# TensorE tick order in the pipelined graph-attention and routing phase

A Trainium2 kernel in raw Bass, reviewed for correctness before it was run.

## The reference

~~~python
import numpy as np
import jax
import jax.numpy as jnp
def _softmax(x, axis=-1):
    return jax.nn.softmax(x, axis=axis)
def _gelu(x):
    return jax.nn.gelu(x, approximate=True)
def _silu(x):
    return jax.nn.silu(x)
def _sigmoid(x):
    return jax.nn.sigmoid(x)
def _layernorm(x, axis=-1, eps=1e-05):
    m = jnp.mean(x, axis=axis, keepdims=True)
    v = jnp.var(x, axis=axis, keepdims=True)
    return (x - m) / jnp.sqrt(v + eps)
def _scatter_add(tgt, idx, src, axis=0):
    return tgt.at[idx].add(src)
def _segment_sum(src, seg, n):
    return jax.ops.segment_sum(src, seg, n)
kernel_name = 'mk_adj_ffn_d1_adj_r2_494dba'
def setup_inputs(seed: int=0):
    np.random.seed(seed)
    _w = jnp.asarray
    def _rec_inputs():
        import jax
        import jax.numpy as jnp
        _gk = jax.random.key(seed)
        x = -0.0002928 + 1 * jax.random.normal(jax.random.fold_in(_gk, 1), (32, 256, 256), jnp.float32)
        _a = jax.random.bernoulli(jax.random.fold_in(_gk, 2), 0.0625, (32, 256, 256))
        adj = _a.astype(jnp.int32)
        return (x, adj)
    x, adj = _rec_inputs()
    def _L0_gnn_setup():
        import jax, jax.numpy as jnp
        import numpy as np
        NEG_SLOPE = 0.2
        key = jax.random.key(seed)
        k1, k2, k3, k4, k5 = jax.random.split(key, 5)
        B, N, H = (8, 512, 256)
        node_features = jax.random.normal(k1, (B, N, H), dtype=jnp.float32)
        adjacency_matrix = jax.random.randint(k2, (B, N, N), 0, 2, dtype=jnp.int32)
        scale = 1.0 / np.sqrt(2 * H)
        attn_w_src = jax.random.uniform(k3, (H,), jnp.float32, -scale, scale)
        attn_w_dst = jax.random.uniform(k4, (H,), jnp.float32, -scale, scale)
        attn_b = jax.random.uniform(k5, (1,), jnp.float32, -scale, scale)
        return {'node_features': node_features, 'adjacency_matrix': adjacency_matrix, 'attn_w_src': attn_w_src, 'attn_w_dst': attn_w_dst, 'attn_b': attn_b}
    _L0_gnn_all = _L0_gnn_setup()
    _L0_gnn_in = {k: v for k, v in _L0_gnn_all.items() if k in ('attn_w_src', 'attn_w_dst', 'attn_b')}
    del _L0_gnn_all
    def _L0_ffn_setup():
        import jax, jax.numpy as jnp
        import numpy as np
        H = 256
        FF = 4 * H
        E = 8
        K = 2
        B, S = (4, 2048)
        key = jax.random.key(seed)
        ks = jax.random.split(key, 4)
        s = 0.02
        return {'x': jax.random.normal(ks[0], (B, S, H), dtype=jnp.float32), 'Wg': jax.random.normal(ks[1], (H, E), dtype=jnp.float32) * s, 'bg': jnp.zeros((E,), dtype=jnp.float32), 'W1': jax.random.normal(ks[2], (E, H, FF), dtype=jnp.float32) * s, 'b1': jnp.zeros((E, FF), dtype=jnp.float32), 'W2': jax.random.normal(ks[3], (E, FF, H), dtype=jnp.float32) * s, 'b2': jnp.zeros((E, H), dtype=jnp.float32)}
    _L0_ffn_all = _L0_ffn_setup()
    _L0_ffn_in = {k: v for k, v in _L0_ffn_all.items() if k in ('Wg', 'bg', 'W1', 'b1', 'W2', 'b2')}
    del _L0_ffn_all
    return {'x': x, 'adj': adj, 'L0_gnn_attn_w_src': _L0_gnn_in['attn_w_src'], 'L0_gnn_attn_w_dst': _L0_gnn_in['attn_w_dst'], 'L0_gnn_attn_b': _L0_gnn_in['attn_b'], 'L0_ffn_Wg': _L0_ffn_in['Wg'], 'L0_ffn_bg': _L0_ffn_in['bg'], 'L0_ffn_W1': _L0_ffn_in['W1'], 'L0_ffn_b1': _L0_ffn_in['b1'], 'L0_ffn_W2': _L0_ffn_in['W2'], 'L0_ffn_b2': _L0_ffn_in['b2']}
def reference(x, adj, L0_gnn_attn_w_src, L0_gnn_attn_w_dst, L0_gnn_attn_b, L0_ffn_Wg, L0_ffn_bg, L0_ffn_W1, L0_ffn_b1, L0_ffn_W2, L0_ffn_b2):
    import jax
    import jax.numpy as jnp
    def _L0_gnn_ref(node_features, adjacency_matrix, attn_w_src, attn_w_dst, attn_b):
        import jax, jax.numpy as jnp
        import numpy as np
        NEG_SLOPE = 0.2
        B, N, H = node_features.shape
        s_src = jnp.einsum('bnh,h->bn', node_features, attn_w_src)
        s_dst = jnp.einsum('bnh,h->bn', node_features, attn_w_dst)
        scores = s_src[:, :, None] + s_dst[:, None, :] + attn_b[0]
        scores = jax.nn.leaky_relu(scores, negative_slope=NEG_SLOPE)
        adj = adjacency_matrix.astype(jnp.float32) + jnp.eye(N, dtype=jnp.float32)[None]
        scores = jnp.where(adj == 0, -jnp.inf, scores)
        attn = jax.nn.softmax(scores, axis=-1)
        return jnp.einsum('bij,bjh->bih', attn, node_features)
    def _L0_ffn_ref(x, Wg, bg, W1, b1, W2, b2):
        import jax, jax.numpy as jnp
        import numpy as np
        H = 256
        FF = 4 * H
        E = 8
        K = 2
        B, S = (4, 2048)
        logits = x @ Wg + bg
        w, idx = jax.lax.top_k(logits, K)
        w = jax.nn.softmax(w, axis=-1)
        h = jax.nn.silu(jnp.einsum('bsh,ehf->ebsf', x, W1) + b1[:, None, None, :])
        y = jnp.einsum('ebsf,efh->ebsh', h, W2) + b2[:, None, None, :]
        comb = jnp.einsum('bske,bsk->ebs', jax.nn.one_hot(idx, E, dtype=x.dtype), w)
        return jnp.einsum('ebsh,ebs->bsh', y, comb)
    x = x + _L0_gnn_ref(_layernorm(x, axis=-1), adj, L0_gnn_attn_w_src, L0_gnn_attn_w_dst, L0_gnn_attn_b)
    x = x + _L0_ffn_ref(_layernorm(x, axis=-1), L0_ffn_Wg, L0_ffn_bg, L0_ffn_W1, L0_ffn_b1, L0_ffn_W2, L0_ffn_b2)
    return x
_drawn_inputs = setup_inputs
def setup_inputs(seed=0):
    import zlib
    import numpy as np
    out = dict(_drawn_inputs(seed))
    spreads = {'L0_ffn_bg': (0.0, 0.1), 'L0_ffn_b1': (0.0, 0.35), 'L0_ffn_b2': (0.0, 0.1)}
    factors = {}
    for name, (base, spread) in spreads.items():
        noise = np.random.default_rng([zlib.crc32(name.encode()), seed]).standard_normal(out[name].shape)
        drawn = base * np.exp(spread * noise) if base else spread * noise
        out[name] = jnp.asarray(drawn.astype(out[name].dtype))
    for name, factor in factors.items():
        out[name] = (out[name] * factor).astype(out[name].dtype)
    return out
~~~

## The kernel before

This version passed the check below.

Parts that the change does not touch are left out, as marked.

~~~python
from contextlib import ExitStack
import concourse.bass as bass
from concourse import mybir
F32 = mybir.dt.float32
F16 = mybir.dt.float16
BF16 = mybir.dt.bfloat16
I32 = mybir.dt.int32
ALU = mybir.AluOpType
ACT = mybir.ActivationFunctionType
AX = mybir.AxisListType
P = 128
GRAPHS = 32
N = 256
H = 256
E = 8
FF = 1024
RB = N // P
KT = H // P
FT = FF // P
TOKENS = GRAPHS * N
TRASH = P
TILE = 256
SUB = TILE // P
TILES = (2 * TOKENS) // TILE + E - 1
REGION = TOKENS + TILE
NULL_BASE = E * REGION
WORDS = H + 4
EPS = 1e-5
SLOPE = 0.2
BIG = 1e30
WSCALE = 256.0
U = 8
BATCH = 4
COLS = BATCH * RB
HALF = KT * FF
STAGES = 46
# ... lines 37 to 52 left out
def build_gat_moe(nc, x, adj, w_src, w_dst, attn_b, w_gate, b_gate, w1, b1, w2, b2, out):
    rows = nc.dram_tensor("expert_rows", [NULL_BASE + TILE, WORDS], F32, kind="Internal").ap()
# ... lines 55 to 60 left out
    with ctx:
        def sb(name, shape, dt):
            return ctx.enter_context(nc.sbuf_tensor(name, shape, dt))[tuple(slice(0, n) for n in shape)]
        def sem(name):
            return ctx.enter_context(nc.semaphore(name))
        ctx.enter_context(nc.allow_non_contiguous_dma(reason="a few small vectors"))
        ctx.enter_context(nc.allow_low_precision(reason="places are whole numbers below 2^24"))
        W = sb("W", [P, E * 4 * HALF], F16)
# ... lines 69 to 168 left out
        bank = [ctx.enter_context(nc.psum_tensor(f"bank{i}", [P, 512], F32)) for i in range(4)]
        o_ps = ctx.enter_context(nc.psum_tensor("o_ps", [P, RB, 512], F32))
        bank += [None, None] + [ctx.enter_context(nc.psum_tensor(f"bank{i}", [P, 512], F32)) for i in (6, 7)]
# ... lines 172 to 247 left out
        CONSTS = 23
        CHOOSE = 13
        PLACE = 12
        PLAN = 18
# ... lines 252 to 259 left out
        SPLIT_STEPS = 2 * ((E - 2 + 1) // 2) + 1
        TURNS = (TILES - SPLIT_STEPS) // 2 - 1
# ... lines 262 to 796 left out
                go_on(peak)
                shifts2(k.back(7))
                go_on(peak)
                copy_logits(k.back(9))
                go_on(choice)
                spread(k.back(2))
                go_on(choice)
                go_on(first_norm)
                go_on(choice)
                go_on(second_norm)
                go_on(choice)
                go_on(first_norm)
                go_on(choice)
                go_on(second_norm)
                go_on(choice)
                mask(k.back(1))
                go_on(choice)
                join(k.back(3))
                for _ in choice:
                    pass
                b = k.back(13)
                if k.o % BATCH == 1 and b.within(GRAPHS):
                    place(b.turn(BATCH), (b.o // BATCH) % 2)
            ticks(dve, tick)
            n = [0]
            def link(ins):
                n[0] += 1
                ins.then_inc(plan_steps, 1)
                dve.wait_ge(plan_steps, n[0])
            def over_tiles(a, width):
                return a.unsqueeze(1).to_broadcast((P, TILES, width))
            link(v.tensor_copy(region_end[:, :], free_at[:, :]))
            link(v.tensor_tensor(tiles_f[:, :], free_at[:, :], coef[:, 0:E], ALU.subtract))
            link(v.tensor_scalar(cnt_i[:, :], tiles_f[:, :], float(TILE - 1), None, ALU.add))
            link(v.tensor_scalar(tiles_i[:, :], cnt_i[:, :], TILE.bit_length() - 1, None, ALU.logical_shift_right))
            link(v.tensor_scalar(tiles_f[:, :], tiles_i[:, :], 1.0, None, ALU.max))
            link(v.tensor_tensor_scan(tile_end[:, :], ones[:, 0:E], tiles_f[:, :], 0.0, ALU.mult, ALU.add))
            link(v.tensor_tensor(tiles_f[:, :], tile_end[:, :], tiles_f[:, :], ALU.subtract))
            link(v.scalar_tensor_tensor(out=coef[:, 0:E], in0=tiles_f[:, :], scalar=-float(TILE), in1=coef[:, 0:E],
                                        op0=ALU.mult, op1=ALU.add))
            link(v.memset(coef[:, E:E + 1], 1e6))
            link(v.tensor_tensor(past[:, :, 0:E], over_tiles(tile_end[:, :], E),
                                 tile_no[:, :].unsqueeze(2).to_broadcast((P, TILES, E)), ALU.is_le))
            link(v.tensor_reduce(tile_e[:, :], past[:, :, 0:E], AX.X, ALU.add))
            link(v.tensor_scalar(tile_rank[:, :], tile_e[:, :], -1.0, float(E), ALU.mult, ALU.add))
            link(v.tensor_scalar(tile_expert[:, :], tile_e[:, :], float(E - 1), None, ALU.min))
            link(v.tensor_tensor(past[:, :, :], over_tiles(expert_no[:, :], E + 1),
                                 tile_e[:, :].unsqueeze(2).to_broadcast((P, TILES, E + 1)), ALU.is_equal))
            link(v.tensor_tensor(past[:, :, :], past[:, :, :], over_tiles(coef[:, :], E + 1), ALU.mult))
            link(v.tensor_reduce(tile_b[:, :], past[:, :, :], AX.X, ALU.add))
            link(v.scalar_tensor_tensor(out=tile_b[:, :], in0=tile_no[:, :], scalar=float(TILE), in1=tile_b[:, :],
                                        op0=ALU.mult, op1=ALU.add))
            link(v.tensor_scalar(tile_base[:, :], tile_b[:, :], float(NULL_BASE), None, ALU.min))
            assert n[0] == PLAN, n
            def split_lo(q):
                dve.wait_ge(w_hi, q + 1)
                a = w_at(q // 2, 2 * (q % 2))
                v.scalar_tensor_tensor(out=W[:, a + HALF:a + 2 * HALF], in0=stage[q % 2][:, :], scalar=WSCALE,
                                       in1=W[:, a:a + HALF], op0=ALU.mult, op1=ALU.subtract).then_inc(w_lo, 1)
            for q in range(4):
                split_lo(q)
            def x_lo(t):
                if t.within(TILES):
                    dve.wait_ge(xT_hi, t.i + 1)
                    v.tensor_tensor(xTl[t.slot(2)][:, :, :], xT_ps, xTh[t.slot(2)][:, :, :], ALU.subtract)\
                        .then_inc(xT_lo, 1)
            def parts(t):
                if t.within(TILES):
                    hi, lo = hid[t.slot(2)]
                    if t.past(2):
                        dve.wait_ge(y_ready, t.i - 1)
                    for j in range(4):
                        dve.wait_ge(silu_ready, 4 * t.i + j + 1)
                        pair = slice(2 * j, 2 * j + 2)
                        v.tensor_copy(hi[:, pair, :], act[j % 2][:, :, :]).then_inc(parts_steps, 1)
                        dve.wait_ge(parts_steps, 2 * (4 * t.i + j) + 1)
                        v.tensor_tensor(lo[:, pair, :], act[j % 2][:, :, :], hi[:, pair, :], ALU.subtract)\
                            .then_inc(parts_steps, 1)
            def sum_up(t):
                if t.within(TILES):
                    e = dve.value_load(tile_expert[0:1, bass.ds(t.i, 1)], min_val=0, max_val=E - 1)
                    dve.wait_ge(y_ready, t.i + 1)
                    if t.past(2):
                        dve.wait_ge(yout_ready, 2 * (t.i - 1))
                    v.scalar_tensor_tensor(out=ysum[t.slot(2)][:, :, :], in0=y_ps[t.slot(2)], scalar=1.0 / WSCALE,
                                           in1=b2_sb[:, bass.ds(e, 1), :].to_broadcast((P, SUB, H)),
                                           op0=ALU.mult, op1=ALU.add).then_inc(ysum_ready, 1)
            def weights(t):
                if t.within(TILES):
                    r = xr[t.slot(2)]
                    dve.wait_ge(xr_in[t.slot(2)], 16 * (t.turn(2) + 1))
                    if t.past(1):
                        dve.wait_ge(weight_steps, 2 * t.i)
                    v.scalar_tensor_tensor(out=place_q[:, :], in0=r[:, :, H + 3], scalar=tile_rank[:, bass.ds(t.i, 1)],
                                           in1=r[:, :, H + 2], op0=ALU.is_equal, op1=ALU.mult)\
                        .then_inc(weight_steps, 1)
                    dve.wait_ge(weight_steps, 2 * t.i + 1)
                    if t.past(2):
                        dve.wait_ge(yout_ready, 2 * (t.i - 1))
                    v.tensor_tensor(place_w[t.slot(2)][:, :], place_q[:, :], r[:, :, H + 1], ALU.add)\
                        .then_inc(weight_steps, 1)
            x_lo(At(2, 0, 0))
            def step(t):
                sum_up(t.back(2))
                parts(t)
                x_lo(t.back(-1))
                weights(t)
                if isinstance(t.i, int) and t.i < E - 2:
                    split_lo(2 * (t.i + 2))
                    split_lo(2 * (t.i + 2) + 1)
            steps(dve, step)
        @block.tensor
        def _(pe):
            mm, tp = nc.tensor.matmul, nc.tensor.transpose
            pe.wait_ge(const_steps, CONSTS)
            pe.wait_ge(vectors_in, 16 * 8)
            tp(b1T_ps, b1_rows[:, :], ident[0:E * FT, 0:E * FT]).then_inc(b1_turned, 1)
            def turn_nf(g):
                if g.within(GRAPHS):
                    pe.wait_ge(nf_ready, 2 * (g.i + 1))
                    if g.past(1):
                        pe.wait_ge(nfT_copied, g.i)
                    for r in range(RB):
                        for k in range(KT):
                            ins = tp(nfT_ps[:, k, r * P:(r + 1) * P], nf[g.slot(4)][:, r, k * P:(k + 1) * P],
                                     ident[:, :])
                    ins.then_inc(nfT_ready, 1)
            def attend(g):
                if g.within(GRAPHS):
                    pe.wait_ge(probsT_ready, g.i + 1)
                    if g.past(1):
                        pe.wait_ge(x2_steps, 3 * g.i)
                    for r in range(RB):
                        for j in range(RB):
                            ins = mm(o_ps[:, r, 0:H + 1], probsT[g.slot(2)][:, j, r * P:(r + 1) * P],
                                     nf[g.slot(4)][:, j, 0:H + 1], start=(j == 0), stop=(j == RB - 1))
                    ins.then_inc(attn_ready, 1)
            def node_scores(g):
                if g.within(GRAPHS):
                    pe.wait_ge(nfT_copied, g.i + 1)
                    if g.past(1):
                        pe.wait_ge(ad_copied, g.i)
                    if g.past(8):
                        pe.wait_ge(logits_copied, g.i - 7)
                    for r in range(RB):
                        for k in range(KT):
                            ins = mm(ad_ps[:, r, :], nfT[g.slot(2)][:, k, r * P:(r + 1) * P], w_sd[:, k, :],
                                     start=(k == 0), stop=(k == KT - 1))
                    ins.then_inc(ad_ready, 1)
            def edge_scores(g):
                if g.within(GRAPHS):
                    pe.wait_ge(diag_ready, g.i + 1)
                    pe.wait_ge(mask_ready, g.i + 1)
                    if g.past(1):
                        pe.wait_ge(exp_ready, 4 * g.i)
                    for j in range(RB):
                        mm(s_ps[:, :, j * P:(j + 1) * P], ones[:, :],
                           diag[g.slot(2)][:, j, :].unsqueeze(1).to_broadcast((P, RB, P)), start=(j == 0), stop=False)
                    mm(s_ps, minus_big[:, :], noedge[g.slot(2)], start=False, stop=True).then_inc(scores_ready, 1)
            def turn_probs(g):
                if g.within(GRAPHS):
                    pe.wait_ge(probs_ready, g.i + 1)
                    if g.past(1):
                        pe.wait_ge(probsT_ready, g.i)
                    for r in range(RB):
                        for j in range(RB):
                            ins = tp(probsT_ps[:, j, r * P:(r + 1) * P], e1[g.slot(2)][:, r, j * P:(j + 1) * P],
                                     ident[:, :])
                    ins.then_inc(probs_turned, 1)
            def turn_xn(g):
                if g.within(GRAPHS):
                    pe.wait_ge(xn_ready, 2 * (g.i + 1))
                    if g.past(1):
                        pe.wait_ge(xnT_copied, g.i)
                    for r in range(RB):
                        for k in range(KT):
                            ins = tp(xnT_ps[:, k, r * P:(r + 1) * P],
                                     rowbuf[:, RB * g.slot(8) + r, k * P:(k + 1) * P], ident[:, :])
                    ins.then_inc(xnT_ready, 1)
            def gate_logits(g):
                if g.within(GRAPHS):
                    pe.wait_ge(xnT_copied, g.i + 1)
                    pe.wait_ge(ad_copied, capped(g.i + 8, GRAPHS))
                    if g.past(1):
                        pe.wait_ge(logits_copied, g.i)
                    for r in range(RB):
                        for k in range(KT):
                            ins = mm(lg_ps[:, r, :], xnT[g.slot(2)][:, k, r * P:(r + 1) * P], wg_sb[:, k, :],
                                     start=(k == 0), stop=(k == KT - 1))
                    ins.then_inc(logits_ready, 1)
            def count(b):
                pe.wait_ge(choose_steps, CHOOSE * (b + 1))
                mm(pre_ps, before[:, :], sel[:, :, :], start=True, stop=False)
                for c in range(COLS - 1):
                    mm(pre_ps[:, c + 1:COLS, :], ones_bf[:, :],
                       sel[:, c:c + 1, :].to_broadcast((P, COLS - 1 - c, E)), start=False, stop=(c == COLS - 2))
                for c in range(COLS):
                    ins = mm(tot_ps, ones_bf[:, :], sel[:, c, :], start=(c == 0), stop=(c == COLS - 1))
                ins.then_inc(prefix_ready, 1)
            def tick(k):
                node_scores(k.back(2))
                turn_probs(k.back(4))
                turn_xn(k.back(8))
                gate_logits(k.back(9))
                attend(k.back(5))
                turn_nf(k.back(1))
                edge_scores(k.back(2))
                b = k.back(13)
                if k.o % BATCH == 1 and b.within(GRAPHS):
                    count(b.turn(BATCH))
            ticks(pe, tick)
            def turn_x(t):
                if t.within(TILES):
                    pe.wait_ge(xr_in[t.slot(2)], 16 * (t.turn(2) + 1))
                    if t.past(1):
                        pe.wait_ge(xT_lo, t.i)
                    for s in range(SUB):
                        for k in range(KT):
                            ins = tp(xT_ps[:, k, s * P:(s + 1) * P], xr[t.slot(2)][:, s, k * P:(k + 1) * P],
                                     ident[:, :])
                    ins.then_inc(xT_ready, 1)
            def hidden(t):
                if t.within(TILES):
                    e = pe.value_load(tile_expert[0:1, bass.ds(t.i, 1)], min_val=0, max_val=E - 1)
                    pe.wait_ge(xT_lo, t.i + 1)
                    if isinstance(t.i, int) and t.i < E:
                        pe.wait_ge(w_lo, 2 * (t.i + 1))
                    for j in range(4):
                        if t.past(1):
                            pe.wait_ge(silu_ready, 4 * (t.i - 1) + j + 1)
                        settle(pe, "pe")
                        for f in (2 * j, 2 * j + 1):
                            n = 0
                            for k in range(KT):
                                for part, xT in ((0, xTh), (0, xTl), (1, xTh)):
                                    at = (part * HALF + k * FF + f * P)
                                    ins = mm(h_ps[j][:, f % 2, :], W[:, bass.ds(e * (4 * HALF) + at, P)],
                                             xT[t.slot(2)][:, k, :], start=(n == 0), stop=(n == 5))
                                    n += 1
                        ins.then_inc(hidden_ready, 1)
            def result(t):
                if t.within(TILES):
                    e = pe.value_load(tile_expert[0:1, bass.ds(t.i, 1)], min_val=0, max_val=E - 1)
                    hi, lo = hid[t.slot(2)]
                    pe.wait_ge(parts_steps, 8 * (t.i + 1))
                    if t.past(2):
                        pe.wait_ge(ysum_ready, t.i - 1)
                    for s in range(SUB):
                        n = 0
                        for f in range(FT):
                            for src, part in ((hi, 2), (lo, 2), (hi, 3)):
                                at = part * HALF + f * H
                                ins = mm(y_ps[t.slot(2)][:, s, :], src[:, f, s * P:(s + 1) * P],
                                         W[:, bass.ds(e * (4 * HALF) + at, H)], start=(n == 0), stop=(n == 3 * FT - 1))
                                n += 1
                    ins.then_inc(y_ready, 1)
            pe.wait_ge(plan_steps, PLAN)
            turn_x(At(2, 0, 0))
            def step(t):
                hidden(t)
                turn_x(t.back(-1))
                result(t.back(1))
            steps(pe, step)
_INS = ["x", "adj", "L0_gnn_attn_w_src", "L0_gnn_attn_w_dst", "L0_gnn_attn_b", "L0_ffn_Wg", "L0_ffn_bg",
        "L0_ffn_W1", "L0_ffn_b1", "L0_ffn_W2", "L0_ffn_b2"]
def kernel(**inputs):
    import numpy as _np
    import concourse.bacc as _bacc
    from concourse import mybir as _mybir
    from concourse.bass_utils import run_bass_kernel_spmd as _run
    nc = _bacc.Bacc("TRN2", target_bir_lowering=False, num_devices=1)
    arrays, args = {}, []
    for name in _INS:
        a = _np.ascontiguousarray(inputs[name])
        arrays[f"in_{name}_dram"] = a
        args.append(nc.dram_tensor(f"in_{name}_dram", a.shape, _mybir.dt.from_np(a.dtype), kind="ExternalInput").ap())
    out = nc.dram_tensor("out_0_dram", (TOKENS + TRASH, H), F32, kind="ExternalOutput").ap()
    build_gat_moe(nc, *args, out)
    r = _run(nc, [arrays], core_ids=[0])
    return r.results[0]["out_0_dram"][:TOKENS].reshape(GRAPHS, N, H)
~~~

## The change

The attention and gating phase is a software pipeline in which every engine runs one tick per graph, with each stage at a fixed lag. The change rearranges TensorE's share of the tick. The turn of the probabilities comes first, and the batch prefix count moves up behind the node scores. The edge scores are issued before the gate logits, and the turn of the next normalised features goes last. The aim is to issue matmuls in an order closer to when their inputs arrive, so that TensorE idles less and the softmax chain starts earlier.

~~~diff
--- before.py
+++ after.py
@@ -993,18 +993,18 @@
                 for c in range(COLS):
                     ins = mm(tot_ps, ones_bf[:, :], sel[:, c, :], start=(c == 0), stop=(c == COLS - 1))
                 ins.then_inc(prefix_ready, 1)
             def tick(k):
+                turn_probs(k.back(4))
                 node_scores(k.back(2))
-                turn_probs(k.back(4))
-                turn_xn(k.back(8))
-                gate_logits(k.back(9))
-                attend(k.back(5))
-                turn_nf(k.back(1))
-                edge_scores(k.back(2))
                 b = k.back(13)
                 if k.o % BATCH == 1 and b.within(GRAPHS):
                     count(b.turn(BATCH))
+                turn_xn(k.back(8))
+                attend(k.back(5))
+                edge_scores(k.back(2))
+                gate_logits(k.back(9))
+                turn_nf(k.back(1))
             ticks(pe, tick)
             def turn_x(t):
                 if t.within(TILES):
                     pe.wait_ge(xr_in[t.slot(2)], 16 * (t.turn(2) + 1))
~~~

## The check

The check is the build for the chip, then a run in the instruction-level simulator with its race detector on. The run must end, and the outputs must be finite and agree with the reference within bounds. The ways it can end:

A. it passes
B. a data race: two accesses to the same memory (SBUF, PSUM or DRAM) that nothing orders, a PSUM bank conflict among them
C. a semaphore race: a wait that different increments can meet, or an increment or clear that is not ordered with a wait and can change what the wait sees
D. deadlock or hang: instructions wait on each other for ever, whether the build finds the cycle, the simulator stops, or the run times out
E. NaN or inf turns up in an output or on the way
F. wrong values: finite, but they differ from the reference by more than the check allows
G. a read of memory that was never written or still holds another tile's data, or an access out of bounds
H. the build refuses the kernel: no space, an operand or instruction that the hardware rules do not allow, or a check of the builder such as low-precision accumulation
I. the chip stops the program with an error

## The review, before the run

No arithmetic, shape, dtype or semaphore count changes. Only TensorE's program order inside `tick(k)` moves. The risks are therefore wait cycles with the other engines' unchanged orders, and PSUM sharing that relied on the old order.

**Gate logits against edge scores (least trusted).**
- The new order issues `edge_scores(k.back(2))` before `gate_logits(k.back(9))`. The old order had them the other way round.
- `edge_scores` blocks on `pe.wait_ge(diag_ready, g.i + 1)`. `diag` holds the destination scores that `node_scores` of the same graph produces in the same tick, so its writer must run at lag 2.
- On VectorE the lag-2 stage shown is `spread(k.back(2))`. It sits after `copy_logits(k.back(9))`.
- `copy_logits(k-9)` must wait for `logits_ready` of graph k-9, which TensorE raises only in `gate_logits(k-9)` of the same tick.

At k = 9:
- TensorE passes `turn_probs(5)`, `node_scores(7)`, `turn_xn(1)` and `attend(4)`, then stops in `edge_scores(7)` for `diag_ready >= 8`.
- VectorE stops in `copy_logits(0)` for `logits_ready >= 1`, with `spread(7)` behind it. `diag_ready` stands at 7.
- `gate_logits(0)` is queued behind `edge_scores(7)`.

Neither engine can move. The Trainium skill's TensorE page says matmuls stay in program order and only weight loads are pulled ahead, so hardware reordering does not help. For k < 9 `gate_logits` is outside the range, so the earlier ticks run.

The body of `spread` is not shown. An existing wait supports this reading. `gate_logits` waits `ad_copied >= g+8`, which is graph k-2 of the same tick. The score copy must therefore come before `copy_logits`, or the old order would itself have hung. That leaves `spread` to turn the copied scores into `diag`. The cycle disappears only if another engine, or a VectorE stage ahead of `copy_logits`, writes `diag`.

**Count moved up.** `count` waits `choose_steps >= CHOOSE * (b + 1)` at k = 4b+13 and now precedes `gate_logits(k-9)`.
- The last logits of batch b are copied in tick 4b+12. If the choice runs in that tick, the move is safe.
- If it runs in tick 4b+13, its steps follow `copy_logits(k-9)` on VectorE, which gives a second cycle at k = 13. The generator's start is not shown.

**ScalarE order.** `edge_scores` waits `exp_ready >= 4*g`, and `turn_nf` now comes after it. If the engine doing the exponentials copies `nfT` of k-1 before them, that is another cycle. This cannot be decided from the visible code.

**Checked and found safe:**
- `ad_ps` and `lg_ps` guard each other. `node_scores(k-2)` still precedes `gate_logits(k-9)` in the tick, so `logits_copied >= g-7` and `ad_copied >= g+8` still name the nearest predecessor.
- `turn_probs` and `node_scores` swap, but each waits only on earlier-tick work: `probs_ready`, `probsT_ready`, `nfT_copied`, `ad_copied`, `logits_copied`.
- `turn_xn` keeps `xnT_copied >= g`, and `gate_logits` keeps `xnT_copied >= g+1` for the graph turned one tick earlier.
- `attend` keeps `probsT_ready` and `x2_steps >= 3*g`, so `o_ps` is drained before it is overwritten.
- `turn_nf` last still feeds `node_scores` one tick later through `nfT_copied`.
- `pre_ps` and `tot_ps` are rewritten only after the next batch's choice, which follows the earlier `place` in VectorE order.
- Accumulation groups remain contiguous within each function, so no `start=True` lands inside an open group.
- Each semaphore's increments per tick are unchanged. Numerics are untouched.

The waits are complete enough that a bad order stalls rather than races. Failure should show as both engines stopped in tick 9, before any output is produced.

Chances: A 10%, B 3%, C 1%, D 83%, E 0.5%, F 1%, G 0.5%, H 0.5%, I 0.5%.

Forecast: D.

## The result

The version deadlocked.

~~~text
DeadlockException: Deadlock detected!
simulate(): machine quiescent with 6 timeline(s) still parked — deadlock:
  core 0 I-137: parked on SemWait { wait: SyncWait { sync_type: semaphore, id: 150, ant_name: Some("x2_steps"), wait_mode: sem_ge_imm, wait_value: Some(15), wait_reg: None }, receive_overhead_ns: 0 }
  core 0 I-2119: parked on SemWait { wait: SyncWait { sync_type: semaphore, id: 137, ant_name: Some("nfT_ready"), wait_mode: sem_ge_imm, wait_value: Some(9), wait_reg: None }, receive_overhead_ns: 4 }
  core 0 I-4003: parked on SemWait { wait: SyncWait { sync_type: semaphore, id: 154, ant_name: Some("logits_ready"), wait_mode: sem_ge_imm, wait_value: Some(1), wait_reg: None }, receive_overhead_ns: 7 }
  core 0 I-4005: parked on DeviceAcquire { device: Engine { engine: DVE, component: WAIT_STAGE }, role: OTHER, parts: DeviceParts { mask: 65535, mode: 0 } }
  core 0 I-6469: parked on SemWait { wait: SyncWait { sync_type: semaphore, id: 141, ant_name: Some("diag_ready"), wait_mode: sem_ge_imm, wait_value: Some(8), wait_reg: None }, receive_overhead_ns: 12 }
  core 0 I-914: parked on SemWait { wait: SyncWait { sync_type: semaphore, id: 130, ant_name: Some("stats1_steps"), wait_mode: sem_ge_imm, wait_value: Some(40), wait_reg: None }, receive_overhead_ns: 8 }
  Core 0: DVE waits for PE, PE waits for DVE.
  The program has branches, so an instruction said to be still to come may never run.
  Core 0: DVE is stuck at I-4003 (TensorTensor, kernel.py:705): logits_ready (Sem154) is 0 and must be >= 1. PE I-6478 (Matmult, kernel.py:984) would add 1, but comes 8 instructions after I-6469, where PE is stuck; 23 more instructions would add to it.
  Core 0: PE is stuck at I-6469 (EventSemaphore, just before kernel.py:953): diag_ready (Sem141) is 7 and must be >= 8. DVE I-4006 (TensorTensor, kernel.py:656) would add 1, but comes 2 instructions after I-4003, where DVE is stuck; 16 more instructions would add to it.
  Core 0: PL is stuck at I-914 (EventSemaphore, just before kernel.py:406): stats1_steps (Sem130) is 36 and must be >= 40. DVE I-4009 (BNStats, kernel.py:602) would add 1, but comes 4 instructions after I-4003, where DVE is stuck; 59 more instructions would add to it.
  Core 0: ACT is stuck at I-2119 (EventSemaphore, just before kernel.py:497): nfT_ready (Sem137) is 8 and must be >= 9. PE I-6484 (Matmult, kernel.py:921) would add 1, but comes 13 instructions after I-6469, where PE is stuck; 15 more instructions would add to it.
[cut]
~~~

## The repair

A later version passed the same check. Against the failing version:

~~~diff
--- before.py
+++ after.py
@@ -994,21 +994,21 @@
                     ins = mm(tot_ps, ones_bf[:, :], sel[:, c, :], start=(c == 0), stop=(c == COLS - 1))
                 ins.then_inc(prefix_ready, 1)
             def tick(k):
                 turn_probs(k.back(4))
                 node_scores(k.back(2))
                 b = k.back(13)
                 if k.o % BATCH == 1 and b.within(GRAPHS):
                     count(b.turn(BATCH))
                 turn_xn(k.back(8))
+                gate_logits(k.back(9))
                 attend(k.back(5))
                 edge_scores(k.back(2))
-                gate_logits(k.back(9))
                 turn_nf(k.back(1))
             ticks(pe, tick)
             def turn_x(t):
                 if t.within(TILES):
                     pe.wait_ge(xr_in[t.slot(2)], 16 * (t.turn(2) + 1))
                     if t.past(1):
                         pe.wait_ge(xT_lo, t.i)
                     for s in range(SUB):
                         for k in range(KT):
~~~

## Why

**Code order first.** Both sides of the cycle run in the same tick, k = 9, the first tick in which `gate_logits(k.back(9))` is within range.

- TensorE, in the failing version, issues `edge_scores(k.back(2))` for graph 7 and then `gate_logits(k.back(9))` for graph 0.
- VectorE, whose code is unchanged, issues `copy_logits(k.back(9))` for graph 0 and then `spread(k.back(2))` for graph 7.

**Who waits for whom.**
- `edge_scores` begins with `pe.wait_ge(diag_ready, g.i + 1)`. For graph 7 that is 8. The tool reports "diag_ready (Sem141) is 7 and must be >= 8", so seven graphs have been supplied and the eighth is missing. The increment would come from VectorE I-4006, which lies behind I-4003, where VectorE is stuck.
- I-4003 waits for the first logits: "logits_ready (Sem154) is 0 and must be >= 1". That increment is the `.then_inc(logits_ready, 1)` of `gate_logits`. The tool puts it at I-6478, "8 instructions after I-6469, where PE is stuck".

TensorE's next increment therefore lies behind its own wait, and so does VectorE's. Ticks before 9 run because `g.within(GRAPHS)` keeps `gate_logits` out, and this agrees with `logits_ready` standing at 0. In the version that passed, `gate_logits(0)` came before `edge_scores(7)`. VectorE could then copy the logits and go on to produce `diag` while TensorE waited.

**The other parked timelines.** ScalarE wants `nfT_ready` at 9, which `turn_nf` of graph 8 would raise at the end of the same TensorE tick. GPSIMD wants `stats1_steps` at 40, which stands at 36; VectorE's next increment of it comes four instructions past its stall. Both hang from the two-engine cycle. The tool's summary names only the pair: "DVE waits for PE, PE waits for DVE."

**The repair.** One line moves: `gate_logits(k.back(9))` goes back ahead of `edge_scores(k.back(2))`. TensorE then raises `logits_ready` before it waits for `diag_ready`, which matches VectorE's order. This cures the fault. The circular dependence is gone, and no wait was weakened or removed.

The repair also puts `gate_logits` ahead of `attend`, as in the version before the change. Nothing shown requires that half of the move. Placing it between `attend` and `edge_scores` is not run.

**What had nothing to do with it.** The repair keeps the rest of the change: `turn_probs` ahead of `node_scores`, `count` moved up, `edge_scores` ahead of `turn_nf`, and `turn_nf` last. That version passed the same check, so those moves together do not deadlock once `gate_logits` is back in place.

**Not settled.** The bodies of `spread` and `copy_logits` are left out. That kernel.py:656 and kernel.py:705 are their lines is inferred from the semaphores and the VectorE order. The report is cut, so the owner of the parked `x2_steps` wait for 15 is not shown.

## On a chip

A chip would hang in the same way, because the increment each of the two engines needs sits behind the other's unsatisfied wait. The Trainium skill's PSUM page says VectorE's queue is strict FIFO and matmuls run in program order, and its page on debugging hangs lists unsatisfiable semaphore waits as a cause of a hang. No chip run is shown.

## The review in hindsight

The forecast was right, and so were the mechanism, the tick and both semaphore values. The deciding step was to set TensorE's new order beside VectorE's unchanged one: "VectorE stops in `copy_logits(0)` for `logits_ready >= 1`, with `spread(7)` behind it." Working this out at k = 9, the first tick with `gate_logits` in range, gave the same 7-against-8 and 0-against-1 that the tool printed.

One link was weaker than it reads. "That leaves `spread` to turn the copied scores into `diag`" was drawn from the `ad_copied` wait and from `spread` being the lag-2 stage shown on VectorE. That wait shows only that the score copy is finished before `gate_logits` can go on, on whichever engine makes it. It does not name the writer of `diag`. The review did state that another engine writing `diag` would undo the cycle, and the tool's naming of VectorE I-4006 closed the point.

The two secondary suspicions, `count` moved up and `turn_nf` placed last, were left open for want of the bodies. The passing repair keeps both placements, so neither is a cycle.

## What to carry to other kernels

When stages are reordered inside one engine's pipeline tick, write that engine's new order beside every other engine's unchanged order and mark each wait and increment. Two engines that exchange results both ways in the same tick must not each wait for the other's result of that tick before signalling its own. Test the order at the first tick in which each delayed stage comes into range, because earlier ticks can run cleanly without it. A semaphore count that balances over the whole loop does not rule out a cycle within one tick.
